# Wavelet-domain linear attention followed by an expert-choice mixture-of-experts feed-forward block

A Trainium2 kernel in raw Bass, and a series of changes to it. Each change is traced through the code, then its result is given.

The kernel gives each engine its own instruction stream in one block: the tensor engine transposes, filters and multiplies into eight PSUM banks, the vector and scalar engines move results out to SBUF, and GpSimd raises variances to powers and adds the shared branch. A 15-round search, two key bits per round, finds each expert's score threshold; the vector and scalar engines count keys above three candidates and the tensor engine sums the counts in `bank[5]`. Between rounds the tensor engine computes part of the shared feed-forward branch, and afterwards an expert loop turns the gathered rows and runs the up, gate and down products. All order across engines comes from counting semaphores, and the vector engine orders most of its own dependent instructions with `link`, which waits on `s_dve`.

## The inputs

The reference program's inputs, by name, type and shape:

~~~text
L0_attn_x: float32 [2, 1024, 128]
L0_attn_h_filter: float32 [4, 128]
L0_attn_g_filter: float32 [4, 128]
L0_attn_h_synth: float32 [4, 128]
L0_attn_g_synth: float32 [4, 128]
L0_attn_norm_gamma: float32 [128]
L0_attn_norm_beta: float32 [128]
L0_ffn_gate_w: float32 [16, 128]
L0_ffn_up_w: float32 [16, 512, 128]
L0_ffn_up_b: float32 [16, 512]
L0_ffn_gw: float32 [16, 512, 128]
L0_ffn_gb: float32 [16, 512]
L0_ffn_down_w: float32 [16, 128, 512]
L0_ffn_down_b: float32 [16, 128]
L0_ffn_sh_gate_w: float32 [256, 128]
L0_ffn_sh_up_w: float32 [256, 128]
L0_ffn_sh_down_w: float32 [128, 256]
~~~

## The kernel

This version passes the check below. Parts that the changes do not touch are left out, as marked.

~~~python
from contextlib import ExitStack
import concourse.bass as bass
from concourse import mybir
ALU = mybir.AluOpType
ACT = mybir.ActivationFunctionType
AX = mybir.AxisListType
F32 = mybir.dt.float32
F16 = mybir.dt.float16
BF16 = mybir.dt.bfloat16
I32 = mybir.dt.int32
U32 = mybir.dt.uint32
U16 = mybir.dt.uint16
P = 128
LN_EPS = 1e-5
ATTN_EPS = 1e-6
HEAD = 8
def wavelet_attention_moe(nc, x, packed, weights, shared, down_b, out):
    NB, SEQ, C = x.shape
    TOK = NB * SEQ
    E, _, KINDS, FT, _ = weights.shape
    SHT = shared.shape[1] // KINDS
    CAP = -(-TOK * 2 // E)
    BLK = TOK // 256
    BPB = BLK // NB
    NT = TOK // P
    N1, N2 = SEQ // 2, SEQ // 4
    ROW = C + E
    GBUF = 7
    CH = CAP // P
    BITS = 30
    AHEAD = 13
    BETWEEN = (2, 2, 2, 2, 2, 2, 1, 1, 1, 1, 1, 1, 1, 0, 0, 0)
    LOW = 14
    HI = 16
    h_rows = nc.dram_tensor("h_rows", [TOK, ROW], F32)
    ctx = ExitStack()
    with ctx:
        ctx.enter_context(nc.allow_low_precision(reason="exact integers"))
        def sb(name, shape, dt=F32):
            return ctx.enter_context(nc.sbuf_tensor(name, shape, dt))
        def sem(name):
            return ctx.enter_context(nc.semaphore(name))
        bank = [ctx.enter_context(nc.psum_tensor(f"bank{i}", [P, 512], F32)) for i in range(8)]
# ... lines 44 to 51 left out
        digit = sb("digit", [P, HI, 8], F16)
        half_pow = sb("half_pow", [P, NT])
        consts = sb("consts", [P, packed.shape[1]])
        taps = consts[:, 0:16]
# ... lines 56 to 68 left out
        logits = sb("logits", [P, 256])
        x_tok = sb("x_tok", [P, NT, C])
        x1 = sb("x1", [P, NT, C])
        hrow = sb("hrow", [P, NT, ROW])
        hT = sb("hT", [P, NT, P])
        wT = sb("wT", [P, E, KINDS, FT, P])
        area = sb("area", [P, 2048 + 4 * 514 + 2 * 516 + 2 * 514 * 2 + 4 * 258])
        at = [0]
        def carve(n, base=None):
            if base is not None:
                at[0] = base
            a = area[:, at[0]:at[0] + n]
            at[0] += n
            return a
        xn_tok = carve(2048, 0).rearrange("p (i c) -> p i c", i=NT)
        xp = carve(4 * 514).rearrange("p (r b n) -> p r b n", r=2, b=NB)
        l1p = carve(2 * 516).rearrange("p (b n) -> p b n", b=NB)
# ... lines 86 to 100 left out
        xselT = carve(2 * CAP, 4104).rearrange("p (s n) -> p s n", s=2)
        hidden = carve(2 * FT * CAP).rearrange("p (s j n) -> p s j n", s=2, j=FT)
        eo = carve(2 * CH * C).rearrange("p (s c d) -> p s c d", s=2, c=CH)
        flat_hT = hT[:, :, :].rearrange("p i t -> p (i t)")
        flat_hrow = hrow[:, :, :].rearrange("p i t -> p (i t)")
        gath = flat_hT[:, 0:GBUF * CH * ROW].rearrange("p (s c r) -> p s c r", s=GBUF, c=CH)
        l2f, expf, qf = (flat_hT[:, 512 * k:512 * k + 512] for k in range(3))
        kT = flat_hrow[:, 0:512]
        vT = flat_hrow[:, 512:512 + 4 * 132].rearrange("p (k c) -> p k c", k=4)
        down_b_bc = x_tok
        junk = sb("junk", [P, 3, 256], BF16)
        sgate = sb("sgate", [P, 2, 512])
        SGB = 1024 // CAP
        sgate_e = sgate[:, :, :].rearrange("p t n -> p (t n)").rearrange("p (s n) -> p s n", n=CAP)
        UP_BANKS = [bank[i] for i in (0, 1, 2, 6, 7)]
        def up_bank(q):
            return UP_BANKS[q % len(UP_BANKS)]
        stats = sb("stats", [P, NT, 6])
        mean_var = sb("mean_var", [P, NT, 2])
        var_eps = sb("var_eps", [P, NT])
        rstd = sb("rstd", [P, NT])
        shift = sb("shift", [P, NT])
        cnt = sb("cnt", [P, 8], BF16)
        neg_half8 = sb("neg_half8", [P, P], BF16)
        below = sb("below", [P, 256], BF16)
        search = sb("search", [P, 16])
        sh_hid = sb("sh_hid", [P, 2, 2, 512])
        sh_up = sb("sh_up", [P, 2, 512])
        sh_down = sb("sh_down", [P, 512])
        itab = sb("itab", [P, 32])
        itabT = sb("itabT", [HI, 256])
        rows = sb("rows", [P, 2, CH, 8], U32)
        s_x = [sem(f"s_x{h}") for h in range(2 * NB)]
        s_db_in = sem("s_db_in")
        s_wT = [sem(f"s_wT{e}") for e in range(E)]
        s_shw = sem("s_shw")
        s_ident = sem("s_ident")
        s_pool = sem("s_pool")
        s_masks = sem("s_masks")
        s_diag = sem("s_diag")
        s_comb = sem("s_comb")
        s_rstd = sem("s_rstd")
        s_const = sem("s_const")
        s_shift = sem("s_shift")
        s_pad = sem("s_pad")
        s_xnv = sem("s_xnv")
        s_xna = sem("s_xna")
        s_h1 = sem("s_h1")
        s_h1a = sem("s_h1a")
        s_h1v = sem("s_h1v")
        s_h2 = sem("s_h2")
        s_vT = sem("s_vT")
        s_kT = sem("s_kT")
        s_attn = sem("s_attn")
        s_attnT = sem("s_attnT")
        s_apv = sem("s_apv")
        s_apa = sem("s_apa")
        s_up2h = sem("s_up2h")
        s_up2 = sem("s_up2")
        s_r1v = sem("s_r1v")
        s_r1a = sem("s_r1a")
        s_stats = sem("s_stats")
        s_aff = sem("s_aff")
        s_x1b = sem("s_x1b")
# ... lines 165 to 224 left out
        s_scat = sem("s_scat")
        s_dve = sem("s_dve")
        s_act = sem("s_act")
        x_v = x.rearrange("b (k p r) c -> p (b k) (r c)", p=P, r=2)
# ... lines 229 to 231 left out
        PHASE = ((1, 0), (0, 1), (1, 1), (0, 2))
        TAPS = (((0, 0), (1, 1), (2, 2)), ((3, 1), (4, 2)))
        def tap_sum(f, k):
            return (taps[:, 8 + 4 * f:9 + 4 * f], comb[:, f, 2:3], taps[:, 11 + 4 * f:12 + 4 * f],
                    comb[:, f, 0:1], comb[:, f, 1:2])[k]
        NORMS = [("x", 0), ("x", 1), ("t", 0), ("t", 1), ("x1", 0), ("t", 2), ("x1", 1), ("t", 3), ("x1", 2), ("x1", 3)]
        def norm_no(kind, g):
            return NORMS.index((kind, g)) + 1
        def norm_tiles_of(n):
            kind, g = NORMS[n - 1]
            return tiles(g) if kind == "x" else group(g)
        LAST = NT // 4 - 1
        def group(g):
            return slice(4 * g, 4 * g + 4)
        def psum_t(i):
            return bank[i // 4][:, (i % 4) * P:(i % 4 + 1) * P]
        def tiles(b):
            return slice(b * NT // NB, (b + 1) * NT // NB)
        ROUNDS = [b for b in range(BITS - LOW - 2, -1, -2)] + [b for b in range(LOW - 2, -1, -2)]
        PERIOD = 5
        EVEN_BANK = (bank[4], bank[7])
        ROUNDS_HIGH = (BITS - LOW) // 2
        def keys_of(r):
            return key[:, 0 if r < ROUNDS_HIGH else 2, :]
        block = ctx.enter_context(nc.Block())
        @block.sync
        def _(sp):
            def load_x(h):
                sp.dma_start(x_tok[:, 4 * h:4 * h + 4, :].rearrange("p (k r) c -> p k (r c)", r=2),
                             x_v[:, 2 * h:2 * h + 2, :]).then_inc(s_x[h], 16)
# ... lines 262 to 285 left out
            sp.wait_ge(s_hstore, 16 * NB)
            sp.wait_ge(s_store, 16 * (NT // 4))
            sp.wait_ge(s_scat, 16 * CH * E)
        @block.gpsimd
        def _(pool):
            step = [0]
            def link(ins):
                step[0] += 1
                ins.then_inc(s_pool, 1)
                pool.wait_ge(s_pool, step[0])
            link(pool.memset(ident[:, :], 0.0))
            pool.affine_select(out=ident[:, :], in_=ident[:, :], compare_op=ALU.not_equal, fill=1.0, base=0,
# ... lines 298 to 329 left out
            def norm_scale(n):
                w = norm_tiles_of(n)
                pool.wait_ge(s_stats, n)
                pool.tensor_tensor(rstd[:, w], var_eps[:, w], half_pow[:, w], ALU.pow).then_inc(s_rstd, 1)
            for n in range(1, len(NORMS) + 1):
                norm_scale(n)
            def shared_add(n):
                pool.wait_ge(s_shdn, n + 1)
                for k in range(4):
                    x1_k = x1[:, 4 * n + k, :]
                    last = pool.tensor_tensor(x1_k, sh_down[:, k * P:(k + 1) * P], x1_k, ALU.add)
                last.then_inc(s_base, 1)
# ... lines 342 to 363 left out
            def scatter(e):
                g, k = divmod(e, 8)
                if e == 0:
                    pool.wait_ge(s_store, 16 * (NT // 4))
                else:
                    pool.wait_ge(s_scat, 16 * CH * e)
# ... lines 370 to 383 left out
        def weigh(act, e):
            act.wait_ge(s_eb, e + 1)
            for c in range(CH):
                act.activation(eo[:, e % 2, c, :], eo[:, e % 2, c, :], ACT.Copy,
                               scale=gath[:, e % GBUF, c, C + e:C + e + 1]).then_inc(s_eo, 1)
        @block.scalar
        def _(act):
            def diagonals(first, scales):
                for k, scale in enumerate(scales):
                    last = act.activation(diag[:, first + k, :], ident[:, :], ACT.Copy, scale=scale)
                last.then_inc(s_diag, 1)
            def norm_tiles(those, dst, src):
                for i in those:
                    last = act.activation(dst(i), src(i), ACT.Identity, bias=shift[:, i:i + 1],
                                          scale=rstd[:, i:i + 1])
                return last
            def norm_x(b):
                act.wait_ge(s_shift, b + 1)
                norm_tiles(range(8 * b + 1, 8 * b + 8, 2), lambda i: xn_tok[:, i, :],
                           lambda i: x_tok[:, i, :]).then_inc(s_xna, 1)
            def keep_xp(b, r):
                act.wait_ge(s_xnT, 2 * b + r + 1)
                act.copy(xp[:, r, b, 1:N1 + 1], bank[2 * b + r][:, :]).then_inc(s_xp, 1)
# ... lines 407 to 431 left out
            def keep_odd(b):
                act.wait_ge(s_up2, b + 1)
                act.copy(r1p[:, b, 2:N1 + 2:2], bank[5 + b][:, 0:N2]).then_inc(s_r1a, 1)
            keep_odd(0)
            def normalise_sum(g):
                act.wait_ge(s_shift, norm_no("t", g))
                norm_tiles(range(4 * g, 4 * g + 4), lambda i: x1[:, i, :], psum_t).then_inc(s_aff, 1)
            def features(g):
                act.wait_ge(s_shift, norm_no("x1", g))
                norm_tiles(range(4 * g, 4 * g + 4), lambda i: hrow[:, i, 0:C],
                           lambda i: x1[:, i, :]).then_inc(s_hna, 1)
            def keep_x1T(g):
                act.wait_ge(s_x1Tp, g + 1)
                act.copy(x1T[:, g % 2, :], bank[6 + g % 2][:, :]).then_inc(s_x1T, 1)
            def keep_hT(g):
                act.wait_ge(s_hTp, g + 1)
                act.copy(hT[:, group(g), :].rearrange("p i t -> p (i t)"), bank[6 + g % 2][:, :]).then_inc(s_hT, 1)
# ... lines 449 to 464 left out
            def keep_down(n):
                act.wait_ge(s_shout, n + 1)
                if n:
                    act.wait_ge(s_base, n)
                act.copy(sh_down[:, :], bank[4][:, :]).then_inc(s_shdn, 1)
            def count_third(r):
                act.wait_ge(s_cand, r + 1)
                act.activation(below[:, :], keys_of(r), ACT.Sign, bias=search[:, 4:5], scale=-1.0,
                               accum_out=cnt[:, 2:3]).then_inc(s_cnta, 1)
            def keep_shared(n, part):
                t, kind = divmod(part, 2)
                if kind:
# ... lines 477 to 483 left out
            def keep_part(r):
                n, part = divmod(r, PERIOD)
                if part < 4:
                    keep_shared(n, part)
                elif n:
                    keep_down(n - 1)
# ... lines 490 to 510 left out
        def _(dve):
            step = [0]
            def link(ins):
                step[0] += 1
                ins.then_inc(s_dve, 1)
                dve.wait_ge(s_dve, step[0])
            def row_stats(n, src):
                w = norm_tiles_of(n)
# ... lines 519 to 525 left out
                link(last)
                dve.tensor_scalar(var_eps[:, w], mean_var[:, w, 1], LN_EPS, None, ALU.add).then_inc(s_stats, 1)
            def norm_shift(n):
                w = norm_tiles_of(n)
                dve.wait_ge(s_rstd, n)
                dve.scalar_tensor_tensor(shift[:, w], mean_var[:, w, 0], -1.0, rstd[:, w], ALU.mult, ALU.mult).then_inc(s_shift, 1)
            def norm_tiles(those, dst, src):
                for i in those:
                    last = dve.tensor_scalar(dst(i), src(i), rstd[:, i:i + 1], shift[:, i:i + 1], ALU.mult, ALU.add)
                return last
            dve.wait_ge(s_ident, 1)
            dve.tensor_reduce(pick[:, :], ident[:, :].rearrange("p (a e) -> p e a", e=8), AX.X, ALU.add)
            dve.tensor_scalar(centre[:, :], ident[:, :], -1.0 / C, None, ALU.add).then_inc(s_centre, 1)
            tok = lambda i: x_tok[:, i, :]
            row_stats(1, tok)
# ... lines 541 to 550 left out
            for b in range(NB):
                dve.wait_ge(s_xp, 2 * b + 2)
                dst = l1p[:, b, 1:N1 + 1]
                for k, (r, o) in enumerate(PHASE):
# ... lines 555 to 559 left out
                    if k < 3:
                        link(ins)
                ins.then_inc(s_l1, 1)
            dve.wait_ge(s_l1, NB)
            def level2(dst, t0, k):
                src = l1p[:, :, k:k + N1:2]
                if k == 0:
                    return dve.tensor_scalar(dst, src, taps[:, t0:t0 + 1], None, ALU.mult)
                return dve.scalar_tensor_tensor(dst, src, taps[:, t0 + k:t0 + k + 1], dst, ALU.mult, ALU.add)
            def add_beta(g):
                dve.tensor_tensor(x_tok[:, group(g), :], x_tok[:, group(g), :],
                                  beta_bc.unsqueeze(1).to_broadcast([P, 4, C]), ALU.add)
            def high1(k):
                r, o = PHASE[k]
                dst, src = h1p[:, 1, 1:N1 + 1], xp[:, r, 1, o:o + N1]
                if k == 0:
                    return dve.tensor_scalar(dst, src, taps[:, 4:5], None, ALU.mult)
                return dve.scalar_tensor_tensor(dst, src, taps[:, 4 + k:5 + k], dst, ALU.mult, ALU.add)
# ... lines 578 to 582 left out
            dve.wait_ge(s_l2, 1)
            link(dve.tensor_scalar(qf[:, :], l2f[:, :], 0.0, None, ALU.max))
            dve.wait_ge(s_exp, 1)
            dve.scalar_tensor_tensor(qf[:, :], expf[:, :], 1.0, qf[:, :], ALU.min, ALU.add).then_inc(s_q, 1)
# ... lines 587 to 593 left out
            for b in range(NB):
                dve.tensor_scalar(kvz[:, b, C:], same8[:, 0:P:HEAD], kv[:, b, C:C + 1], None, ALU.mult)
            dve.tensor_tensor(kvz[:, :, 0:C], kv[:, :, 0:C],
                              same8[:, :].unsqueeze(1).to_broadcast([P, NB, P]), ALU.mult).then_inc(s_kvm, 1)
            link(high1(1))
            link(high1(2))
            dve.wait_ge(s_nd, 1)
            nd = [bank[6 + b][:, 0:2 * (C + 16)].rearrange("p (t c) -> p t c", t=2) for b in range(NB)]
            dve.tensor_scalar(rden[:, 0, :, :], nd[0][:, :, C:], ATTN_EPS, None, ALU.add)
            link(dve.tensor_scalar(rden[:, 1, :, :], nd[1][:, :, C:], ATTN_EPS, None, ALU.add))
            link(dve.reciprocal(rden[:, :, :, :], rden[:, :, :, :]))
            for b in range(NB):
                dve.tensor_tensor(attn_tok[:, b, :, :].rearrange("p t (h d) -> p t h d", d=HEAD),
                                  nd[b][:, :, 0:C].rearrange("p t (h d) -> p t h d", d=HEAD),
                                  rden[:, b, :, :].unsqueeze(3).to_broadcast([P, N2 // P, C // HEAD, HEAD]),
                                  ALU.mult).then_inc(s_attn, 1)
            high1(3).then_inc(s_h1v, 1)
            dve.wait_ge(s_xna, NB)
# ... lines 612 to 614 left out
            for b in range(NB):
# ... lines 616 to 620 left out
                for k, o in TAPS[0]:
                    ins = dve.scalar_tensor_tensor(dst, ap_[:, b, o:o + N2], tap_sum(0, k),
                                                   dst if k else EVEN_BANK[b][:, 0:N2], ALU.mult, ALU.add)
                    if k < 2:
                        link(ins)
                ins.then_inc(s_r1v, 1)
            def x1_t(i):
                return x1[:, i, :]
            def stats_of_sum(g):
                dve.wait_ge(s_up1, g + 1)
                row_stats(norm_no("t", g), psum_t)
            def block_out(g):
                dve.wait_ge(s_aff, g + 1)
                link(dve.tensor_tensor(x1[:, group(g), :], x1[:, group(g), :],
                                       gamma_bc.unsqueeze(1).to_broadcast([P, 4, C]), ALU.mult))
                dve.tensor_tensor(x1[:, group(g), :], x1[:, group(g), :], x_tok[:, group(g), :], ALU.add).then_inc(s_x1b, 1)
            def stats_of_x1(g):
                dve.wait_ge(s_x1b, g + 1)
                row_stats(norm_no("x1", g), x1_t)
# ... lines 640 to 650 left out
                if g < LAST:
                    norm_shift(norm_no("t", g + 1))
                stats_of_x1(g)
            norm_shift(norm_no("x1", LAST))
            dve.wait_ge(s_logit, 1)
            dve.tensor_tensor(logits[:, :].rearrange("p (r e k) -> p r e k", r=2, e=E),
                              bank[4][:, 0:256].rearrange("p (r e k) -> p r e k", r=2, e=E),
                              rstd[:, :].rearrange("p (k r) -> p r k", r=2).unsqueeze(2).to_broadcast([P, 2, E, BLK]),
                              ALU.mult).then_inc(s_scaled, 1)
            dve.wait_ge(s_score, 1)
            high, low1, both = (key[:, k, :] for k in range(3))
            link(dve.tensor_scalar(bits[:, 0, :], score2[:, :].bitcast(I32), LOW, None, ALU.arith_shift_right))
            dve.tensor_copy(high, bits[:, 0, :])
            thr, reached, cand, base, ktab, found = (search[:, a:b] for a, b in ((0, 1), (1, 2), (2, 5), (5, 8), (8, 11),
                                                                                 (14, 15)))
            dve.memset(thr, -0.5)
            for k in range(3):
                dve.memset(ktab[:, k:k + 1], float(k + 1))
                last = dve.memset(cand[:, k:k + 1], float((k + 1) << ROUNDS[0]) - 0.5)
            last.then_inc(s_cand, 1)
            dve.wait_ge(s_cand, 1)
            keys = high
            for r, bit in enumerate(ROUNDS):
                for k in range(2):
                    last = dve.tensor_scalar(junk[:, k, :], keys, cand[:, k:k + 1], 0.0, ALU.is_ge, ALU.add,
                                             accum_out=cnt[:, k:k + 1])
                last.then_inc(s_cnt, 1)
                if r == 0:
                    link(dve.tensor_scalar(bits[:, 1, :], score2[:, :].bitcast(I32), (1 << LOW) - 1, None, ALU.bitwise_and))
                    dve.tensor_scalar(low1, bits[:, 1, :], 1.0, None, ALU.add)
                if bit:
                    dve.wait_ge(s_dve, step[0])
                    if r < NT - 4:
                        last = norm_tiles([4 + r], lambda i: hrow[:, i, 0:C], x1_t)
                        if r % 4 == 3:
                            last.then_inc(s_hnv, 1)
                    link(dve.scalar_tensor_tensor(base, ktab, float(1 << (bit - 2)), thr.to_broadcast([P, 3]), ALU.mult, ALU.add))
                elif r < NT - 4:
                    last = norm_tiles([4 + r], lambda i: hrow[:, i, 0:C], x1_t)
                    if r % 4 == 3:
                        last.then_inc(s_hnv, 1)
                dve.wait_ge(s_tot, r + 1)
                link(dve.tensor_scalar(search[:, 11:14], bank[5][:, 509:512], float(CAP), 0.0, ALU.is_ge, ALU.add,
                                       accum_out=reached))
                if bit:
                    dve.scalar_tensor_tensor(cand, reached.to_broadcast([P, 3]), float(1 << bit), base, ALU.mult,
                                             ALU.add).then_inc(s_cand, 1)
                    dve.wait_ge(s_cand, r + 2)
                ins = dve.scalar_tensor_tensor(thr, reached, float(1 << bit), thr, ALU.mult, ALU.add)
                step[0] += 1
                ins.then_inc(s_dve, 1)
                if not bit:
                    dve.wait_ge(s_dve, step[0])
                    link(dve.tensor_scalar(found, thr, 0.5, None, ALU.add))
                    if keys is high:
                        dve.tensor_scalar(junk[:, 0, :], high, found, float(1 << (LOW + 1)), ALU.is_gt, ALU.mult)
                        link(dve.scalar_tensor_tensor(both, high, found, low1, ALU.is_equal, ALU.mult))
                        dve.tensor_tensor(both, both, junk[:, 0, :], ALU.max)
                        dve.memset(thr, 0.5)
                        for k in range(3):
                            last = dve.memset(cand[:, k:k + 1], float((k + 1) << ROUNDS[r + 1]) + 0.5)
                        last.then_inc(s_cand, 1)
                        dve.wait_ge(s_cand, r + 2)
                        keys = both
            gt, eq, scan_gt, scan_eq = (sel[:, k, :] for k in range(4))
            slot_gt, slot_eq = slot_f[:, 0, :], slot_f[:, 1, :]
            dve.tensor_scalar(gt, both, found, 0.0, ALU.is_gt, ALU.add, accum_out=cnt[:, 0:1])
            dve.tensor_scalar(eq, both, found, 0.0, ALU.is_equal, ALU.add,
                              accum_out=cnt[:, 1:2]).then_inc(s_cnt, 1)
            dve.wait_ge(s_cnt, len(ROUNDS) + 1)
            dve.tensor_tensor_scan(scan_gt, gt, gt, 0.0, ALU.add, ALU.max)
            link(dve.tensor_tensor_scan(scan_eq, eq, eq, 0.0, ALU.add, ALU.max))
            dve.wait_ge(s_tot, len(ROUNDS) + 1)
            dve.scalar_tensor_tensor(slot_gt, scan_gt, bank[5][:, 510:511], gt, ALU.add, ALU.mult)
            dve.scalar_tensor_tensor(slot_eq, scan_eq, bank[5][:, 511:512], eq, ALU.add, ALU.mult).then_inc(s_pos, 1)
            dve.wait_ge(s_posT, 1)
            link(dve.tensor_scalar(slot_i[:, 0, :].rearrange("p (r k e) -> p r k e", r=2, k=BLK),
                                   bank[5][:, 0:256].rearrange("p (r e k) -> p r k e", r=2, k=BLK),
                                   -1.0, None, ALU.add))
            dve.tensor_scalar(slot_i[:, 1, :], slot_i[:, 0, :], 4, None, ALU.arith_shift_right)
            link(dve.tensor_scalar(slot_i[:, 2, :], slot_i[:, 0, :], HI - 1, None, ALU.bitwise_and))
            link(dve.tensor_copy(slot_h[:, :, :], slot_i[:, 1:3, :]))
            def one_hot(dst, k, g):
                part = slot_h[:, k, :].rearrange("p (n e) -> p n e", e=8)[:, g::2, :]
                return dve.tensor_tensor(dst[:, g::2, :, :], part.unsqueeze(2).to_broadcast([P, NT, HI, 8]),
                                         digit[:, :, :].unsqueeze(1).to_broadcast([P, NT, HI, 8]), ALU.is_equal)
            def times_token(g):
                lo = one_lo[:, g::2, :, :]
                tok_g = token_no[:, :].rearrange("p (n e) -> p n e", e=8)[:, g::2, :]
                return dve.tensor_tensor(lo, lo, tok_g.unsqueeze(2).to_broadcast([P, NT, HI, 8]), ALU.mult)
            def own_expert(g):
                dve.wait_ge(s_tab, g + 1)
                link(dve.tensor_tensor(ext[:, 0:P].rearrange("p (b e) -> p b e", e=8),
                                       bank[6 + g][:, 0:P].rearrange("p (b e) -> p b e", e=8),
                                       pick[:, :].unsqueeze(1).to_broadcast([P, HI, 8]), ALU.mult))
                dve.tensor_reduce(itab[:, g * HI:(g + 1) * HI], ext[:, 0:P].rearrange("p (b e) -> p b e", e=8), AX.X,
                                  ALU.add).then_inc(s_itab, 1)
            def keep_table(g):
                dve.wait_ge(s_itT, g + 1)
                dve.tensor_copy(itabT[:, g * P:(g + 1) * P], bank[5][0:HI, 0:P]).then_inc(s_itTe, 1)
            def slot_rows(g):
                dve.wait_ge(s_spread, g + 1)
                link(dve.tensor_tensor(ext[:, P:2 * P].rearrange("p (g e a) -> p g e a", g=CH, e=8),
                                       bank[5][:, P:2 * P].rearrange("p (g a e) -> p g e a", g=CH, e=8),
                                       pick[:, :].unsqueeze(1).unsqueeze(1).to_broadcast([P, CH, 8, 8]), ALU.mult))
                dve.tensor_reduce(rows[:, g, :, :].rearrange("p c e -> p (c e)"),
                                  ext[:, P:2 * P].rearrange("p (m a) -> p m a", a=8), AX.X, ALU.add).then_inc(s_rows, 1)
# ... lines 758 to 766 left out
            for t in range(SHT):
                dve.wait_ge(s_shsil, SHT * LAST + t + 1)
                dve.wait_ge(s_shu, SHT * LAST + t + 1)
                dve.tensor_tensor(sh_hid[:, LAST % 2, t, :], bank[2 + t][:, :], sgate[:, t, :], ALU.mult).then_inc(s_lasthid, 1)
            own_expert(1)
            keep_table(1)
            slot_rows(1)
            def keep_x(e):
                dve.wait_ge(s_xsT, e + 1)
                if e >= 2:
                    dve.wait_ge(s_gu, FT * (e - 1))
                dve.tensor_copy(xselT[:, e % 2, :], bank[5][:, 0:CAP]).then_inc(s_xs, 1)
            def add_bias(e):
                dve.wait_ge(s_dn, e + 1)
                if e >= 2:
                    dve.wait_ge(s_scat, 16 * CH * (e - 1))
                dve.tensor_tensor(eo[:, e % 2, :, :], bank[3 + e % 2][:, 0:CAP].rearrange("p (c d) -> p c d", c=CH),
                                  down_b_bc[:, e, :].unsqueeze(1).to_broadcast([P, CH, C]), ALU.add).then_inc(s_eb, 1)
# ... lines 785 to 790 left out
            for q in range(E * FT):
# ... lines 792 to 795 left out
                dve.scalar_tensor_tensor(hidden[:, e % 2, j, :], up_bank(q)[:, 0:CAP], biasT[:, 0, j, e:e + 1],
                                         sgate_e[:, q % SGB, :], ALU.add, ALU.mult).then_inc(s_hid, 1)
                if j == 1 and e > 0:
                    add_bias(e - 1)
# ... lines 800 to 803 left out
        def _(pe):
            pe.wait_ge(s_ident, 1)
            def stay_warm(n, spare):
                for _ in range(n):
                    pe.matmul(spare[:, 0:P], ident[:, :], ident[:, :], start=True, stop=True)
# ... lines 809 to 812 left out
            def turn_xn(b, r):
                pe.wait_ge((s_xnv, s_xna)[r], b + 1)
                for k in range(BPB):
                    last = pe.transpose(bank[2 * b + r][:, k * P:(k + 1) * P], xn_tok[:, 2 * (b * BPB + k) + r, :],
                                        ident[:, :])
                last.then_inc(s_xnT, 1)
            def analyse_high(k):
                r, o = PHASE[k]
                return pe.matmul(bank[4][:, :], diag[:, k, :], xp[:, r, 0, o:o + N1], start=(k == 0), stop=(k == 3))
# ... lines 822 to 831 left out
            def place(n, t):
                blk, par = divmod(4 * n + t, 2)
                return blk // BPB, par, (blk % BPB) * P, bank[n][:, t * P:(t + 1) * P]
            def add_xn(n):
                pe.wait_ge(s_xp, 2 * (n // 2) + 2)
                for t in range(4):
                    b, par, m0, dst = place(n, t)
                    pe.matmul(dst, xp[:, par, b, m0 + 1:m0 + 1 + P], ident[:, :], start=(t == 0), stop=False,
                              is_transpose=True, skip_group_check=True)
            def synth(n, those, band, d0):
                for t in those:
                    b, par, m0, dst = place(n, t)
                    for k, o in TAPS[par]:
                        last = pe.matmul(dst, band[:, b, m0 + o:m0 + o + P], diag[:, d0 + k, :], start=False,
                                         stop=(d0 == 4 and o == 2), skip_group_check=True)
                return last
            def synth2_high(n, those=range(4)):
                pe.wait_ge((s_h1a, s_h1v)[n // 2], 1)
                pe.wait_ge(s_diag, 2)
                synth(n, those, h1p, 9)
            def synth2_low(n):
                pe.wait_ge(s_diag, 3)
                pe.wait_ge(s_r1v, n // 2 + 1)
                pe.wait_ge(s_r1a, n // 2 + 1)
                synth(n, range(4), r1p, 4).then_inc(s_up1, 1)
            def synth1_even(b):
                for k, o in TAPS[0]:
                    last = pe.matmul(EVEN_BANK[b][:, 0:N2], diag[:, 9 + k, :], h2p[:, b, o:o + N2], start=(k == 0),
                                     stop=(o == 2))
                last.then_inc(s_up2h, 1)
            def synth1_odd(b, band, d0):
                for k, o in TAPS[1]:
                    last = pe.matmul(bank[5 + b][:, 0:N2], diag[:, d0 + k, :], band[:, b, o:o + N2],
                                     start=(d0 == 9 and k == 3), stop=(d0 == 4 and o == 2), skip_group_check=True)
                return last
            add_xn(0)
            add_xn(1)
# ... lines 869 to 914 left out
            def turn_x1(n):
                pe.wait_ge(s_x1b, n + 1)
                if n >= 2:
                    pe.wait_ge(s_x1T, n - 1)
                for t in range(4):
                    last = pe.transpose(bank[6 + n % 2][:, t * P:(t + 1) * P], x1[:, 4 * n + t, :], ident[:, :])
                last.then_inc(s_x1Tp, 1)
# ... lines 922 to 926 left out
            def features_T(n):
                pe.wait_ge(s_hna, 1)
                if n == 0:
                    pe.wait_ge(s_x1T, LAST + 1)
                if n:
                    pe.wait_ge(s_hnv, n)
                if n >= 2:
                    pe.wait_ge(s_hT, n - 1)
                for t in range(4):
                    last = pe.transpose(bank[6 + n % 2][:, t * P:(t + 1) * P], hrow[:, 4 * n + t, 0:C], ident[:, :])
                last.then_inc(s_hTp, 1)
            def router(n):
                pe.wait_ge(s_x1T, n + 1)
                for t in range(4):
                    blk, par = divmod(4 * n + t, 2)
                    o = par * P + blk
                    last = pe.matmul(bank[4][:, o:par * P + P:BLK], x1T[:, n % 2, t * P:(t + 1) * P], gate_cT[:, :],
                                     start=True, stop=True)
                return last
            WARM_T = (0, 8, 8, 0)
            WARM_1 = 2
            WARM_I, WARM_E, WARM_S, WARM_L, WARM_C = 0, 0, 3, 3, 3
            pe.wait_ge(s_gc, 1)
            for g in range(1, LAST + 1):
                turn_x1(g)
                router(g - 1)
                stay_warm(WARM_T[g], bank[5])
            last = router(LAST)
            last.then_inc(s_logit, 1)
            stay_warm(WARM_L, bank[7])
            pe.wait_ge(s_scaled, 1)
            for r in range(2):
                last = pe.transpose(bank[5][:, r * P:(r + 1) * P], logits[:, r * P:(r + 1) * P], ident[:, :])
            last.then_inc(s_scT, 1)
            features_T(0)
            pe.wait_ge(s_masks, 1)
            def count(n):
                pe.wait_ge(s_cand, n)
                pe.matmul(bank[5][:, 509:512], same8_bf[:, :], cnt[:, 4:7], start=True, stop=False, skip_group_check=True)
                pe.wait_ge(s_cnta, n)
                pe.matmul(bank[5][:, 511:512], neg_half8[:, :], cnt[:, 2:3], start=False, stop=False, skip_group_check=True)
                pe.wait_ge(s_cnt, n)
                pe.matmul(bank[5][:, 509:511], same8_bf[:, :], cnt[:, 0:2], start=False, stop=True,
                          skip_group_check=True).then_inc(s_tot, 1)
            def shared_up(n, t, kind):
                if n:
                    pe.wait_ge((s_shsil, s_shupe)[kind], SHT * (n - 1) + t + 1)
                pe.wait_ge(s_hT, n + 1)
                rhs = hT[:, 4 * n:4 * n + 4, :].rearrange("p i t -> p (i t)")
                pe.matmul(bank[2 * kind + t][:, :], sh_wT[:, 2 * kind + t, :], rhs, start=True,
                          stop=True).then_inc((s_shg, s_shu)[kind], 1)
            def shared_down(n, t):
                if n < LAST:
                    pe.wait_ge(s_shhid, SHT * (n + 1))
                else:
                    pe.wait_ge(s_lasthid, SHT)
                if n:
                    pe.wait_ge(s_shdn, n)
                for k in range(SHT):
                    last = pe.matmul(bank[4][:, t * P:(t + 1) * P], sh_hid[:, n % 2, k, t * P:(t + 1) * P], sh_wT[:, 4 + k, :],
                                     start=(k == 0), stop=(k == SHT - 1))
                if t == 3:
                    last.then_inc(s_shout, 1)
            pe.wait_ge(s_shw, 16)
            pe.wait_ge(s_score, 1)
            for r in range(len(ROUNDS)):
                count(r + 1)
                n, part = divmod(r, PERIOD)
                if n < LAST and part < 4:
                    shared_up(n, part // 2, part % 2)
                    if n:
                        shared_down(n - 1, part)
                if r in (3, 7, 11):
                    features_T((r + 1) // 4)
            pe.wait_ge(s_cnt, len(ROUNDS) + 1)
            pe.matmul(bank[5][:, 510:511], earlier[:, :], cnt[:, 0:1], start=True, stop=True)
            pe.matmul(bank[5][:, 511:512], same8_bf[:, :], cnt[:, 0:1], start=True, stop=False)
            pe.matmul(bank[5][:, 511:512], earlier[:, :], cnt[:, 1:2], start=False, stop=True).then_inc(s_tot, 1)
            for t in range(4):
                shared_down(LAST - 1, t)
            pe.wait_ge(s_pos, 1)
            for r in range(2):
                for k in range(2):
                    last = pe.matmul(bank[5][:, r * P:(r + 1) * P], slot_f[:, k, r:256:2], ident_h[:, :], start=(k == 0),
                                     stop=(k == 1))
            last.then_inc(s_posT, 1)
            for t in range(4):
                shared_up(LAST, t // 2, t % 2)
            stay_warm(WARM_I, bank[6])
            def table(g):
                pe.wait_ge(s_hot, g + 1)
                for i in range(NT):
                    n = 2 * i + g
                    last = pe.matmul(bank[6 + g][:, 0:P], one_hi[:, n, :, :].rearrange("p a e -> p (a e)"),
                                     one_lo[:, n, :, :].rearrange("p b e -> p (b e)"), start=(i == 0), stop=(i == NT - 1))
                last.then_inc(s_tab, 1)
            def turn_table(g):
                pe.wait_ge(s_itab, g + 1)
                pe.transpose(bank[5][0:HI, 0:P], itab[:, g * HI:(g + 1) * HI], ident[:, :]).then_inc(s_itT, 1)
            def spread(g):
                pe.wait_ge(s_itTe, g + 1)
                pe.matmul(bank[5][:, P:2 * P], sel_lo[:, :], itabT[:, g * P:(g + 1) * P], start=True,
                          stop=True).then_inc(s_spread, 1)
# ... lines 1030 to 1033 left out
            pe.wait_ge(s_shsil, SHT * (LAST + 1))
            stay_warm(WARM_1, bank[1])
            pe.wait_ge(s_rows, 1)
            turn_table(1)
            spread(1)
            def turn_x(e):
                pe.wait_ge(s_gath[e % GBUF], 16 * CH * (e // GBUF + 1))
                if e == 0:
                    pe.wait_ge(s_rows, 2)
                else:
                    pe.wait_ge(s_xs, e)
                for c in range(CH):
                    last = pe.transpose(bank[5][:, c * P:(c + 1) * P], gath[:, e % GBUF, c, 0:C], ident[:, :])
                last.then_inc(s_xsT, 1)
            LAG = 2
            def down(q):
                e, j = divmod(q, FT)
                pe.wait_ge(s_hid, q + 1)
                if q == FT:
                    pe.wait_ge(s_lastbase, 1)
                if j == 0 and e >= 2:
                    pe.wait_ge(s_eb, e - 1)
                for c in range(CH):
                    last = pe.matmul(bank[3 + e % 2][:, c * P:(c + 1) * P], hidden[:, e % 2, j, c * P:(c + 1) * P],
                                     wT[:, e, 2, j, :], start=(j == 0 and c == 0), stop=(j == FT - 1),
                                     skip_group_check=True)
                if j == FT - 1:
                    last.then_inc(s_dn, 1)
            for t in range(4):
                shared_down(LAST, t)
            turn_x(0)
            for q in range(E * FT):
                e, j = divmod(q, FT)
                if j == 0:
                    pe.wait_ge(s_wT[e], 16)
                    pe.wait_ge(s_xs, e + 1)
                if q >= len(UP_BANKS):
                    pe.wait_ge(s_hid, q - len(UP_BANKS) + 1)
                pe.matmul(up_bank(q)[:, 0:CAP], wT[:, e, 0, j, :], xselT[:, e % 2, :], start=True, stop=True)
                pe.matmul(up_bank(q)[:, CAP:2 * CAP], wT[:, e, 1, j, :], xselT[:, e % 2, :], start=True,
                          stop=True).then_inc(s_gu, 1)
                if q >= LAG:
                    down(q - LAG)
                if j == 1 and e + 1 < E:
                    turn_x(e + 1)
            for q in range(E * FT - LAG, E * FT):
                down(q)
_OUTS = [((2, 1024, 128), 'float32')]
def _laid_out(inputs):
    import numpy as np
    v = {k: np.asarray(a) for k, a in inputs.items()}
    attn = lambda n: v["L0_attn_" + n]
    ffn = lambda n: v["L0_ffn_" + n]
    E, F, D = ffn("up_w").shape
    ft, sh = F // 128, ffn("sh_up_w").shape[0] // 128
    bias = [b.reshape(E, ft, 128).transpose(2, 1, 0).reshape(128, ft * E) for b in (ffn("up_b"), ffn("gb"))]
    packed = np.concatenate([attn(n).T for n in ("h_filter", "g_filter", "h_synth", "g_synth")]
                            + [ffn("gate_w").T] + bias
                            + [np.broadcast_to(attn(n), (128, D)) for n in ("norm_gamma", "norm_beta")], axis=1)
    rise = [w.reshape(E, ft, 128, D).transpose(0, 3, 1, 2) for w in (ffn("up_w"), ffn("gw"))]
    fall = ffn("down_w").reshape(E, D, ft, 128).transpose(0, 3, 2, 1)
    weights = np.stack(rise + [fall], axis=2)
    s_rise = [w.reshape(sh, 128, D).transpose(2, 0, 1) for w in (ffn("sh_gate_w"), ffn("sh_up_w"))]
    s_fall = ffn("sh_down_w").reshape(D, sh, 128).transpose(2, 1, 0)
    shared = np.concatenate(s_rise + [s_fall], axis=1)
    return {n: np.ascontiguousarray(a) for n, a in (("x", attn("x")), ("packed", packed), ("weights", weights),
                                                    ("shared", shared), ("down_b", ffn("down_b")))}
def kernel(**inputs):
# ... lines 1102 to 1107 left out
    for name, a in _laid_out(inputs).items():
        arrays[f"in_{name}_dram"] = a
        args.append(nc.dram_tensor(f"in_{name}_dram", a.shape, _mybir.dt.from_np(a.dtype), kind="ExternalInput").ap())
    for i, (shape, dtype) in enumerate(_OUTS):
        dt = _mybir.dt.from_np(_np.dtype(dtype))
        args.append(nc.dram_tensor(f"out_{i}_dram", shape, dt, kind="ExternalOutput").ap())
    wavelet_attention_moe(nc, *args)
    r = _run(nc, [arrays], core_ids=[0])
    return r.results[0]["out_0_dram"]
~~~

## The check

Each version is built for the chip and then run in the instruction-level simulator with its race detector on. The run must end, and the outputs must be finite and agree with the reference within bounds. A version can fail by a data race (a PSUM bank conflict among them), a semaphore race, a deadlock, NaN or inf, wrong values, a read of memory that it has not written, or a refusal by the build. The simulator fills memory that was never written with NaN and refuses most reads of bytes that still belong to an earlier tile.

## Change 1, to the kernel above

This one passes the check and is taken as given; some later changes start from it.

~~~diff
--- before.py
+++ after.py
@@ -945,7 +945,7 @@
                 return last
             WARM_T = (0, 8, 8, 0)
             WARM_1 = 2
-            WARM_I, WARM_E, WARM_S, WARM_L, WARM_C = 0, 0, 3, 3, 3
+            WARM_I, WARM_E, WARM_S, WARM_L, WARM_C = 0, 0, 6, 3, 10
             pe.wait_ge(s_gc, 1)
             for g in range(1, LAST + 1):
                 turn_x1(g)
@@ -987,6 +987,7 @@
                                      start=(k == 0), stop=(k == SHT - 1))
                 if t == 3:
                     last.then_inc(s_shout, 1)
+            stay_warm(WARM_C, bank[7])
             pe.wait_ge(s_shw, 16)
             pe.wait_ge(s_score, 1)
             for r in range(len(ROUNDS)):
@@ -996,6 +997,8 @@
                     shared_up(n, part // 2, part % 2)
                     if n:
                         shared_down(n - 1, part)
+                if part == 4:
+                    stay_warm(WARM_S, bank[6 + n % 2])
                 if r in (3, 7, 11):
                     features_T((r + 1) // 4)
             pe.wait_ge(s_cnt, len(ROUNDS) + 1)
@@ -1074,7 +1077,7 @@
                           stop=True).then_inc(s_gu, 1)
                 if q >= LAG:
                     down(q - LAG)
-                if j == 1 and e + 1 < E:
+                if j == 2 and e + 1 < E:
                     turn_x(e + 1)
             for q in range(E * FT - LAG, E * FT):
                 down(q)
~~~

## Change 2, on top of change 1

~~~diff
--- before.py
+++ after.py
@@ -669,7 +669,10 @@
                 last = dve.memset(cand[:, k:k + 1], float((k + 1) << ROUNDS[0]) - 0.5)
             last.then_inc(s_cand, 1)
             dve.wait_ge(s_cand, 1)
+            def raise_thr(bit):
+                return dve.scalar_tensor_tensor(thr, reached, float(1 << bit), thr, ALU.mult, ALU.add)
             keys = high
+            owed = None
             for r, bit in enumerate(ROUNDS):
                 for k in range(2):
                     last = dve.tensor_scalar(junk[:, k, :], keys, cand[:, k:k + 1], 0.0, ALU.is_ge, ALU.add,
@@ -678,6 +681,8 @@
                 if r == 0:
                     link(dve.tensor_scalar(bits[:, 1, :], score2[:, :].bitcast(I32), (1 << LOW) - 1, None, ALU.bitwise_and))
                     dve.tensor_scalar(low1, bits[:, 1, :], 1.0, None, ALU.add)
+                if owed is not None:
+                    link(raise_thr(owed))
                 if bit:
                     dve.wait_ge(s_dve, step[0])
                     if r < NT - 4:
@@ -696,11 +701,10 @@
                     dve.scalar_tensor_tensor(cand, reached.to_broadcast([P, 3]), float(1 << bit), base, ALU.mult,
                                              ALU.add).then_inc(s_cand, 1)
                     dve.wait_ge(s_cand, r + 2)
-                ins = dve.scalar_tensor_tensor(thr, reached, float(1 << bit), thr, ALU.mult, ALU.add)
-                step[0] += 1
-                ins.then_inc(s_dve, 1)
-                if not bit:
-                    dve.wait_ge(s_dve, step[0])
+                    owed = bit
+                else:
+                    owed = None
+                    link(raise_thr(bit))
                     link(dve.tensor_scalar(found, thr, 0.5, None, ALU.add))
                     if keys is high:
                         dve.tensor_scalar(junk[:, 0, :], high, found, float(1 << (LOW + 1)), ALU.is_gt, ALU.mult)
~~~

The change moves the update of `thr` in rounds with a nonzero `bit` from the end of the round to the next round, after that round's counts are issued. Two things are to be checked: whether `raise_thr(owed)` reads `reached` before the next round overwrites it, and whether `thr` has received every owed step, each once, before `base` or `found` is computed from it.

Each round's `reached` is the `accum_out` of a linked `tensor_scalar` over `bank[5][:, 509:512]`. In the next round `link(raise_thr(owed))` is issued behind the two compares and ahead of `dve.wait_ge(s_tot, r + 1)` and the next write of `reached`. `link` adds one to `step[0]` and one to `s_dve` and waits for that count, so the raise has read `reached` before it is overwritten.

`ROUNDS` holds the bits 14, 12, ..., 0 and 12, 10, ..., 0: 15 rounds, 13 of them nonzero. Each of the 13 sets `owed = bit`, and the following round raises by it once. Rounds 7 and 14 first pay the raise owed for bit 2, then run `link(raise_thr(bit))` for their own bit 0 and set `owed = None`, which makes 15 raises.

`base` is issued behind the linked raise, so it sees every earlier step; the current one enters through `reached` in `cand`. `found` is issued behind the linked raise of bit 0. Round 8 owes nothing, so `dve.memset(thr, 0.5)` stands as its start.

Verdict: it passes the check.

Result: the version passed the check.

## Change 3, to the kernel above

~~~diff
--- before.py
+++ after.py
@@ -669,7 +669,10 @@
                 last = dve.memset(cand[:, k:k + 1], float((k + 1) << ROUNDS[0]) - 0.5)
             last.then_inc(s_cand, 1)
             dve.wait_ge(s_cand, 1)
+            def raise_thr(bit):
+                return dve.scalar_tensor_tensor(thr, reached, float(1 << bit), thr, ALU.mult, ALU.add)
             keys = high
+            owed = None
             for r, bit in enumerate(ROUNDS):
                 for k in range(2):
                     last = dve.tensor_scalar(junk[:, k, :], keys, cand[:, k:k + 1], 0.0, ALU.is_ge, ALU.add,
@@ -678,6 +681,8 @@
                 if r == 0:
                     link(dve.tensor_scalar(bits[:, 1, :], score2[:, :].bitcast(I32), (1 << LOW) - 1, None, ALU.bitwise_and))
                     dve.tensor_scalar(low1, bits[:, 1, :], 1.0, None, ALU.add)
+                if owed is not None:
+                    link(raise_thr(owed))
                 if bit:
                     dve.wait_ge(s_dve, step[0])
                     if r < NT - 4:
@@ -996,6 +1001,8 @@
                     shared_up(n, part // 2, part % 2)
                     if n:
                         shared_down(n - 1, part)
+                if part == 4:
+                    stay_warm(WARM_S, bank[6 + n % 2])
                 if r in (3, 7, 11):
                     features_T((r + 1) // 4)
             pe.wait_ge(s_cnt, len(ROUNDS) + 1)
~~~

The change defines `raise_thr`, sets `owed` to `None` with a conditional call on it, keeps the existing `thr` update, and adds `stay_warm` matmuls in every fifth counting round. Two things are to be checked: whether `thr` is raised exactly once per round with `step` matching `s_dve`, and whether `keep_hT` has read `bank[6 + n % 2]` before `stay_warm` writes it.

`owed = None` is the only assignment to `owed`, so `if owed is not None:` is false in all 15 rounds and `raise_thr` issues nothing. The kept `ins = dve.scalar_tensor_tensor(thr, reached, float(1 << bit), thr, ALU.mult, ALU.add)` runs once per round, with one `step[0] += 1` and one `ins.then_inc(s_dve, 1)`. Increments and `step` therefore stay equal, and `thr` moves once per round.

`part == 4` holds at `r` 4, 9 and 14, with `n` 0, 1 and 2, so three matmuls each go to banks 6, 7 and 6. `features_T(0)`, `features_T(1)` and `features_T(2)` filled those banks before the rounds, at `r` 3 and at `r` 7. `shared_up(0, ...)` at `r` 0, `shared_up(1, ...)` at `r` 5 and `shared_up(2, ...)` at `r` 10 wait for `s_hT` at 1, 2 and 3, which `keep_hT` raises on its read of the bank.

The next fills, `features_T(2)` and `features_T(3)`, come behind the warm matmuls of `r` 4 and 9. The Trainium skill's page "TensorE: Matmul & The Clock Gate" states that matmuls complete in program order, so no transposed tile is overwritten.

Verdict: it passes the check.

Result: the version passed the check.

## Change 4, on top of change 1

~~~diff
--- before.py
+++ after.py
@@ -669,7 +669,10 @@
                 last = dve.memset(cand[:, k:k + 1], float((k + 1) << ROUNDS[0]) - 0.5)
             last.then_inc(s_cand, 1)
             dve.wait_ge(s_cand, 1)
+            def raise_thr(bit):
+                return dve.scalar_tensor_tensor(thr, reached, float(1 << bit), thr, ALU.mult, ALU.add)
             keys = high
+            owed = None
             for r, bit in enumerate(ROUNDS):
                 for k in range(2):
                     last = dve.tensor_scalar(junk[:, k, :], keys, cand[:, k:k + 1], 0.0, ALU.is_ge, ALU.add,
@@ -998,7 +1001,7 @@
                     if n:
                         shared_down(n - 1, part)
                 if part == 4:
-                    stay_warm(WARM_S, bank[6 + n % 2])
+                    stay_warm(WARM_S, bank[4])
                 if r in (3, 7, 11):
                     features_T((r + 1) // 4)
             pe.wait_ge(s_cnt, len(ROUNDS) + 1)
~~~

The change adds a `raise_thr` function and an `owed` variable to the threshold search, and points the `stay_warm` matmuls of every fifth round at `bank[4]`. Two things are to be checked: whether `thr` is still raised once per round by the existing instruction, and whether `bank[4]` keeps the sums of `shared_down` until `keep_down` has copied them to `sh_down`.

`raise_thr` is called nowhere and `owed` is never read. Each of the 15 rounds keeps its own update of `thr`, with one `step[0] += 1` and one `ins.then_inc(s_dve, 1)`, so the threshold moves as in the version it starts from.

`part == 4` holds at `r` 4, 9 and 14. At `r` 4 the last results written to `bank[4]` are the router logits, whose read raised `s_scaled`, already awaited. At `r` 5 to 8 `shared_down(0, 0)` to `shared_down(0, 3)` fill its four 128-column blocks, and the last raises `s_shout` to 1. `keep_down(0)` waits for that and copies all 512 columns on the scalar engine, raising `s_shdn`.

At `r` 9 `count(10)` waits for `s_cand`, `s_cnta` and `s_cnt` at 10, none raised by the copy. `keep_part(9)` issues the copy; in its first four parts `keep_part(r)` has to come behind `count_third(r)`, since it takes a `shared_up` product that stands behind `count(r + 1)`, and the scalar engine's program issues the fifth part, the copy, behind `count_third(r)` too. Six matmuls with `start=True` then write `bank[4][:, 0:P]`. The wait on the copy, `pe.wait_ge(s_shdn, n)`, stands in `shared_down(1, 0)` at `r` 10, behind them. Read and writes share one bank on all partitions unordered, a collision the Trainium skill's page "PSUM — Partial Sum Buffer" says hardware does not arbitrate.

Verdict: it fails with a data race.

Result: the version failed with a data race.

~~~text
PsumBankConflict: PSUM bank conflict (core 0): Activation READ(bank4) and the earlier PE WRITE(bank4) both use PSUM bank 4, partitions 0-31, and nothing orders them: the earlier instruction is PE instruction #302 and engine Activation is only synchronized with PE instructions through #296. Two engines may not access one 2048-byte PSUM bank within the same 32-partition quadrant at the same time, reads included and whether or not their bytes overlap (here partitions 0-127 on PE and 0-127 on Activation): the bank is one single-ported RAM per partition and the hardware does not arbitrate. On trn2 the NEFF runs to completion and NRT reports TRAINIUM_NC_ERROR_TYPE_PSUM_COLLISION (NRT_EXEC_COMPLETED_WITH_ERR, code 1004), a colliding read can return corrupted data and a colliding Activation or DVE write is mostly dropped; measured for every pairing of a PE write, an Activation read or write and a DVE read or write in one block, clean across quadrants and across banks. Order the two with a semaphore wait, or put them on different banks. (neuron-cc's scheduler fences such pairs, in a pass concourse does not run; Tile serializes the accesses to each PSUM bank.)
[cut]
~~~

## Change 5, on top of change 2

~~~diff
--- before.py
+++ after.py
@@ -1001,8 +1001,6 @@
                     shared_up(n, part // 2, part % 2)
                     if n:
                         shared_down(n - 1, part)
-                if part == 4:
-                    stay_warm(WARM_S, bank[6 + n % 2])
                 if r in (3, 7, 11):
                     features_T((r + 1) // 4)
             pe.wait_ge(s_cnt, len(ROUNDS) + 1)
~~~

The change removes the `stay_warm` matmuls that the tensor engine issued in every fifth counting round. Two things are to be checked: whether the order between `features_T` and `keep_hT` on `bank[6]` and `bank[7]` rests on semaphores rather than on the removed matmuls, and whether the deferred `raise_thr` is ordered against `reached` and `base` by waits alone, whatever the pace of `count`.

`stay_warm` issues matmuls without a `then_inc`, so its removal takes away no increment. `features_T(n)` writes `bank[6 + n % 2]` and raises `s_hTp`; `keep_hT(g)` waits for `s_hTp` at `g + 1`, reads the bank and raises `s_hT`. `features_T(2)` and `features_T(3)`, which reuse banks 6 and 7, wait for `s_hT` at 1 and 2, the reads by `keep_hT(0)` and `keep_hT(1)`. `features_T(0)` waits for `s_x1T` at 4, so the four `keep_x1T` reads of these banks are over as well.

In a round the vector engine issues `link(raise_thr(owed))`, then for a nonzero bit the linked `base`, then `dve.wait_ge(s_tot, r + 1)` and the linked write of `reached`. Each `link` waits on `s_dve`, so the raise has read `reached` and written `thr` before `base` starts, even if `s_tot` already stands at `r + 1`.

In the other direction `count(r + 2)` begins with a wait for `s_cand` at `r + 2`. That increment sits on a write of `cand` issued behind the linked read of `bank[5][:, 509:512]`, so a quicker tensor engine stops there.

Verdict: it passes the check.

Result: the version passed the check.
